# Top MLP of the DLRM tower: first layer of batch half 0 moved into the last pipeline steps, with new PSUM banks and SBUF homes for its activations

A Trainium2 kernel in raw Bass, reviewed for correctness before it was run.

## The reference

~~~python
import numpy as np
import jax
import jax.numpy as jnp
def _softmax(x, axis=-1):
    return jax.nn.softmax(x, axis=axis)
def _gelu(x):
    return jax.nn.gelu(x, approximate=True)
def _silu(x):
    return jax.nn.silu(x)
def _sigmoid(x):
    return jax.nn.sigmoid(x)
def _layernorm(x, axis=-1, eps=1e-05):
    m = jnp.mean(x, axis=axis, keepdims=True)
    v = jnp.var(x, axis=axis, keepdims=True)
    return (x - m) / jnp.sqrt(v + eps)
def _scatter_add(tgt, idx, src, axis=0):
    return tgt.at[idx].add(src)
def _segment_sum(src, seg, n):
    return jax.ops.segment_sum(src, seg, n)
kernel_name = 'mk_dlrm_tower_d1_rec_r8_7e53a9'
def setup_inputs(seed: int=0):
    np.random.seed(seed)
    _w = jnp.asarray
    def _rec_inputs():
        import jax
        import jax.numpy as jnp
        _tk = jax.random.key(seed)
        dense_ctx = jax.random.normal(jax.random.fold_in(_tk, 190), (1024, 16), jnp.float32)
        ids = jnp.stack([jax.random.randint(jax.random.fold_in(_tk, 200 + f), (1024,), 0, v, jnp.int32) for f, v in enumerate([1250, 1000, 1000, 12500, 12500, 1250, 1000, 12500, 12500, 1250, 125000, 1000, 1250, 125000, 1250, 125000, 1250, 125000, 125000, 125000, 1000, 1000, 12500, 1000, 1250, 1250, 1000, 12500, 1000, 1000, 125000, 1250])], axis=1)
        tbl_0 = 0.05 * jax.random.normal(jax.random.fold_in(_tk, 500 + 0), (1250, 16), jnp.float32)
        tbl_1 = 0.05 * jax.random.normal(jax.random.fold_in(_tk, 500 + 1), (1000, 16), jnp.float32)
        tbl_2 = 0.05 * jax.random.normal(jax.random.fold_in(_tk, 500 + 2), (1000, 16), jnp.float32)
        tbl_3 = 0.05 * jax.random.normal(jax.random.fold_in(_tk, 500 + 3), (12500, 16), jnp.float32)
        tbl_4 = 0.05 * jax.random.normal(jax.random.fold_in(_tk, 500 + 4), (12500, 16), jnp.float32)
        tbl_5 = 0.05 * jax.random.normal(jax.random.fold_in(_tk, 500 + 5), (1250, 16), jnp.float32)
        tbl_6 = 0.05 * jax.random.normal(jax.random.fold_in(_tk, 500 + 6), (1000, 16), jnp.float32)
        tbl_7 = 0.05 * jax.random.normal(jax.random.fold_in(_tk, 500 + 7), (12500, 16), jnp.float32)
        tbl_8 = 0.05 * jax.random.normal(jax.random.fold_in(_tk, 500 + 8), (12500, 16), jnp.float32)
        tbl_9 = 0.05 * jax.random.normal(jax.random.fold_in(_tk, 500 + 9), (1250, 16), jnp.float32)
        tbl_10 = 0.05 * jax.random.normal(jax.random.fold_in(_tk, 500 + 10), (125000, 16), jnp.float32)
        tbl_11 = 0.05 * jax.random.normal(jax.random.fold_in(_tk, 500 + 11), (1000, 16), jnp.float32)
        tbl_12 = 0.05 * jax.random.normal(jax.random.fold_in(_tk, 500 + 12), (1250, 16), jnp.float32)
        tbl_13 = 0.05 * jax.random.normal(jax.random.fold_in(_tk, 500 + 13), (125000, 16), jnp.float32)
        tbl_14 = 0.05 * jax.random.normal(jax.random.fold_in(_tk, 500 + 14), (1250, 16), jnp.float32)
        tbl_15 = 0.05 * jax.random.normal(jax.random.fold_in(_tk, 500 + 15), (125000, 16), jnp.float32)
        tbl_16 = 0.05 * jax.random.normal(jax.random.fold_in(_tk, 500 + 16), (1250, 16), jnp.float32)
        tbl_17 = 0.05 * jax.random.normal(jax.random.fold_in(_tk, 500 + 17), (125000, 16), jnp.float32)
        tbl_18 = 0.05 * jax.random.normal(jax.random.fold_in(_tk, 500 + 18), (125000, 16), jnp.float32)
        tbl_19 = 0.05 * jax.random.normal(jax.random.fold_in(_tk, 500 + 19), (125000, 16), jnp.float32)
        tbl_20 = 0.05 * jax.random.normal(jax.random.fold_in(_tk, 500 + 20), (1000, 16), jnp.float32)
        tbl_21 = 0.05 * jax.random.normal(jax.random.fold_in(_tk, 500 + 21), (1000, 16), jnp.float32)
        tbl_22 = 0.05 * jax.random.normal(jax.random.fold_in(_tk, 500 + 22), (12500, 16), jnp.float32)
        tbl_23 = 0.05 * jax.random.normal(jax.random.fold_in(_tk, 500 + 23), (1000, 16), jnp.float32)
        tbl_24 = 0.05 * jax.random.normal(jax.random.fold_in(_tk, 500 + 24), (1250, 16), jnp.float32)
        tbl_25 = 0.05 * jax.random.normal(jax.random.fold_in(_tk, 500 + 25), (1250, 16), jnp.float32)
        tbl_26 = 0.05 * jax.random.normal(jax.random.fold_in(_tk, 500 + 26), (1000, 16), jnp.float32)
        tbl_27 = 0.05 * jax.random.normal(jax.random.fold_in(_tk, 500 + 27), (12500, 16), jnp.float32)
        tbl_28 = 0.05 * jax.random.normal(jax.random.fold_in(_tk, 500 + 28), (1000, 16), jnp.float32)
        tbl_29 = 0.05 * jax.random.normal(jax.random.fold_in(_tk, 500 + 29), (1000, 16), jnp.float32)
        tbl_30 = 0.05 * jax.random.normal(jax.random.fold_in(_tk, 500 + 30), (125000, 16), jnp.float32)
        tbl_31 = 0.05 * jax.random.normal(jax.random.fold_in(_tk, 500 + 31), (1250, 16), jnp.float32)
        _rk = jax.random.fold_in(_tk, 7)
        W_top1 = 0.0693375 * jax.random.normal(jax.random.fold_in(_tk, 801), (208, 512), jnp.float32)
        W_top2 = 0.0441942 * jax.random.normal(jax.random.fold_in(_tk, 802), (512, 256), jnp.float32)
        W_top3 = 0.0625 * jax.random.normal(jax.random.fold_in(_tk, 803), (256, 1), jnp.float32)
        b_top1 = jnp.zeros((512,), jnp.float32)
        b_top2 = jnp.zeros((256,), jnp.float32)
        return (dense_ctx, ids, tbl_0, tbl_1, tbl_2, tbl_3, tbl_4, tbl_5, tbl_6, tbl_7, tbl_8, tbl_9, tbl_10, tbl_11, tbl_12, tbl_13, tbl_14, tbl_15, tbl_16, tbl_17, tbl_18, tbl_19, tbl_20, tbl_21, tbl_22, tbl_23, tbl_24, tbl_25, tbl_26, tbl_27, tbl_28, tbl_29, tbl_30, tbl_31, W_top1, b_top1, W_top2, b_top2, W_top3)
    dense_ctx, ids, tbl_0, tbl_1, tbl_2, tbl_3, tbl_4, tbl_5, tbl_6, tbl_7, tbl_8, tbl_9, tbl_10, tbl_11, tbl_12, tbl_13, tbl_14, tbl_15, tbl_16, tbl_17, tbl_18, tbl_19, tbl_20, tbl_21, tbl_22, tbl_23, tbl_24, tbl_25, tbl_26, tbl_27, tbl_28, tbl_29, tbl_30, tbl_31, W_top1, b_top1, W_top2, b_top2, W_top3 = _rec_inputs()
    def _L0_rec_setup():
        import jax, jax.numpy as jnp
        import numpy as np
        B, M, D = (2048, 32, 16)
        LAYERS = [64, 64, 64]
        key = jax.random.key(seed)
        ks = jax.random.split(key, 4)
        inp = {'embeddings': jax.random.normal(ks[0], (B, M, D), dtype=jnp.float32)}
        hk_1 = M
        for i, hk in enumerate(LAYERS):
            scale = (2.0 / (M * hk_1 + hk)) ** 0.5
            inp[f'W{i}'] = jax.random.normal(ks[i + 1], (M, hk_1, hk), dtype=jnp.float32) * scale
            hk_1 = hk
        return inp
    _L0_rec_all = _L0_rec_setup()
    _L0_rec_in = {k: v for k, v in _L0_rec_all.items() if k in ('W0', 'W1', 'W2')}
    del _L0_rec_all
    return {'dense_ctx': dense_ctx, 'ids': ids, 'tbl_0': tbl_0, 'tbl_1': tbl_1, 'tbl_2': tbl_2, 'tbl_3': tbl_3, 'tbl_4': tbl_4, 'tbl_5': tbl_5, 'tbl_6': tbl_6, 'tbl_7': tbl_7, 'tbl_8': tbl_8, 'tbl_9': tbl_9, 'tbl_10': tbl_10, 'tbl_11': tbl_11, 'tbl_12': tbl_12, 'tbl_13': tbl_13, 'tbl_14': tbl_14, 'tbl_15': tbl_15, 'tbl_16': tbl_16, 'tbl_17': tbl_17, 'tbl_18': tbl_18, 'tbl_19': tbl_19, 'tbl_20': tbl_20, 'tbl_21': tbl_21, 'tbl_22': tbl_22, 'tbl_23': tbl_23, 'tbl_24': tbl_24, 'tbl_25': tbl_25, 'tbl_26': tbl_26, 'tbl_27': tbl_27, 'tbl_28': tbl_28, 'tbl_29': tbl_29, 'tbl_30': tbl_30, 'tbl_31': tbl_31, 'W_top1': W_top1, 'b_top1': b_top1, 'W_top2': W_top2, 'b_top2': b_top2, 'W_top3': W_top3, 'L0_rec_W0': _L0_rec_in['W0'], 'L0_rec_W1': _L0_rec_in['W1'], 'L0_rec_W2': _L0_rec_in['W2']}
def reference(dense_ctx, ids, tbl_0, tbl_1, tbl_2, tbl_3, tbl_4, tbl_5, tbl_6, tbl_7, tbl_8, tbl_9, tbl_10, tbl_11, tbl_12, tbl_13, tbl_14, tbl_15, tbl_16, tbl_17, tbl_18, tbl_19, tbl_20, tbl_21, tbl_22, tbl_23, tbl_24, tbl_25, tbl_26, tbl_27, tbl_28, tbl_29, tbl_30, tbl_31, W_top1, b_top1, W_top2, b_top2, W_top3, L0_rec_W0, L0_rec_W1, L0_rec_W2):
    import jax
    import jax.numpy as jnp
    def _L0_rec_ref(embeddings, W0, W1, W2):
        import jax, jax.numpy as jnp
        import numpy as np
        B, M, D = (2048, 32, 16)
        LAYERS = [64, 64, 64]
        x0 = embeddings
        xk = x0
        outs = []
        for W in (W0, W1, W2):
            xk = jax.nn.relu(jnp.einsum('bmd,bhd,mhk->bkd', x0, xk, W))
            outs.append(jnp.sum(xk, axis=2))
        return jnp.concatenate(outs, axis=1)
    e = jnp.stack([tbl_0[ids[:, 0]], tbl_1[ids[:, 1]], tbl_2[ids[:, 2]], tbl_3[ids[:, 3]], tbl_4[ids[:, 4]], tbl_5[ids[:, 5]], tbl_6[ids[:, 6]], tbl_7[ids[:, 7]], tbl_8[ids[:, 8]], tbl_9[ids[:, 9]], tbl_10[ids[:, 10]], tbl_11[ids[:, 11]], tbl_12[ids[:, 12]], tbl_13[ids[:, 13]], tbl_14[ids[:, 14]], tbl_15[ids[:, 15]], tbl_16[ids[:, 16]], tbl_17[ids[:, 17]], tbl_18[ids[:, 18]], tbl_19[ids[:, 19]], tbl_20[ids[:, 20]], tbl_21[ids[:, 21]], tbl_22[ids[:, 22]], tbl_23[ids[:, 23]], tbl_24[ids[:, 24]], tbl_25[ids[:, 25]], tbl_26[ids[:, 26]], tbl_27[ids[:, 27]], tbl_28[ids[:, 28]], tbl_29[ids[:, 29]], tbl_30[ids[:, 30]], tbl_31[ids[:, 31]]], axis=1)
    z = _L0_rec_ref(e, L0_rec_W0, L0_rec_W1, L0_rec_W2)
    z = z.reshape(z.shape[0], -1)
    h = jnp.concatenate([z, dense_ctx], axis=1)
    h = jnp.maximum(h @ W_top1 + b_top1, 0.0)
    h = jnp.maximum(h @ W_top2 + b_top2, 0.0)
    y = h @ W_top3
    return y
_drawn_inputs = setup_inputs
def setup_inputs(seed=0):
    import zlib
    import numpy as np
    out = dict(_drawn_inputs(seed))
    spreads = {'b_top1': (0.0, 2.0), 'b_top2': (0.0, 0.8)}
    factors = {'tbl_0': 8.0,
     'tbl_1': 8.0,
     'tbl_2': 8.0,
     'tbl_3': 8.0,
     'tbl_4': 8.0,
     'tbl_5': 8.0,
     'tbl_6': 8.0,
     'tbl_7': 8.0,
     'tbl_8': 8.0,
     'tbl_9': 8.0,
     'tbl_10': 8.0,
     'tbl_11': 8.0,
     'tbl_12': 8.0,
     'tbl_13': 8.0,
     'tbl_14': 8.0,
     'tbl_15': 8.0,
     'tbl_16': 8.0,
     'tbl_17': 8.0,
     'tbl_18': 8.0,
     'tbl_19': 8.0,
     'tbl_20': 8.0,
     'tbl_21': 8.0,
     'tbl_22': 8.0,
     'tbl_23': 8.0,
     'tbl_24': 8.0,
     'tbl_25': 8.0,
     'tbl_26': 8.0,
     'tbl_27': 8.0,
     'tbl_28': 8.0,
     'tbl_29': 8.0,
     'tbl_30': 8.0,
     'tbl_31': 8.0,
     'L0_rec_W0': 3.631,
     'L0_rec_W1': 8.0,
     'L0_rec_W2': 8.0,
     'dense_ctx': 7.422}
    for name, (base, spread) in spreads.items():
        noise = np.random.default_rng([zlib.crc32(name.encode()), seed]).standard_normal(out[name].shape)
        drawn = base * np.exp(spread * noise) if base else spread * noise
        out[name] = jnp.asarray(drawn.astype(out[name].dtype))
    for name, factor in factors.items():
        out[name] = (out[name] * factor).astype(out[name].dtype)
    return out
~~~

## The kernel before

This version passed the check below.

~~~python
from contextlib import ExitStack
import numpy as np
import concourse.bass as bass
from concourse import mybir
F32 = mybir.dt.float32
I32 = mybir.dt.int32
ALU = mybir.AluOpType
ACT = mybir.ActivationFunctionType
SUMS = 5
BATCH, FIELDS, DIM, HID = 1024, 32, 16, 64
P128 = 128
QUAD = 32
TILES = BATCH // P128
DPP = 4
PPT = DIM // DPP
PAIRS = TILES * PPT
COLS = DPP * P128
CHUNK = COLS // 2
ROT = P128 // FIELDS
L1_FULL = FIELDS // 2 // ROT
L1_TILES = L1_FULL + 1
WHEEL = FIELDS + FIELDS // 2
DVE_PAIRS = 3
MT = FIELDS // 4
GROUP = 4
GROUPS = 2 * MT // GROUP
TPC = FIELDS // PPT
TOP1, TOP2 = 512, 256
M1, M2 = TOP1 // P128, TOP2 // P128
PICKED = 12
SPREAD = 125
WARM = (26, 8, 11, 4, 5, 30)
HALF = BATCH // 2
def small_tables(sizes):
    return sorted((n for n in range(FIELDS) if sizes[n] <= 10 * SPREAD and sizes[n] % SPREAD == 0),
                  key=lambda n: sizes[n])[:PICKED]
def build_program(nc, dense_t, ids, ids_picked, tables, w0_fwd, w0_bwd, w1_cin, w2_cin,
                  w_top1, b_top1, w_top2, b_top2, w_top3, y_out):
    ctx = ExitStack()
    with ctx:
        def sb(name, shape, dt=F32):
            return ctx.enter_context(nc.sbuf_tensor(name, shape, dt))
        def pb(name, shape):
            return ctx.enter_context(nc.psum_tensor(name, shape, F32))
        def sem(name):
            return ctx.enter_context(nc.semaphore(name))
        ids_sb = sb("ids_sb", [P128, FIELDS], I32)
        rows = sb("rows", [P128, FIELDS, DIM])
        ids0_sb = sb("ids0_sb", [P128, FIELDS], I32)
        rows0 = sb("rows0", [P128, FIELDS, DIM])
        ids_wide = sb("ids_wide", [SPREAD, PICKED, P128], I32)
        rows4 = sb("rows4", [P128, DIM, 4, FIELDS])
        ident = sb("ident", [P128, P128])
        x4 = sb("x4", [P128, 2, COLS])
        rot = sb("rot", [P128, 2, L1_TILES, COLS])
        z1 = sb("z1", [P128, 2, L1_TILES, COLS])
        xb = sb("xb", [P128, PPT, MT, COLS])
        z = sb("z", [P128, 2, 2, GROUP, COLS])
        r12 = sb("r12", [P128, PPT, COLS])
        r3 = sb("r3", [HID, PPT, COLS])
        r = [r12[0:HID, :, :], r12[HID:P128, :, :], r3[:, :, :]]
        zacc = [sb("zacc12", [P128, COLS]), sb("zacc3", [HID, COLS])]
        zsum = [sb("zsum12", [P128, BATCH]), sb("zsum3d", [HID + DIM, BATCH])]
        w0_sb = sb("w0_sb", [P128, L1_TILES, HID])
        w0b_sb = sb("w0b_sb", [P128, L1_FULL, HID])
        w1_sb = sb("w1_sb", [P128, 2 * MT, HID])
        w2_sb = sb("w2_sb", [P128, 2 * MT, HID])
        wt1_sb = sb("wt1_sb", [P128, 2, TOP1])
        wt2_sb = sb("wt2_sb", [P128, M1, TOP2])
        wt3_sb = sb("wt3_sb", [P128, M2])
        bt1_sb = sb("bt1_sb", [P128, M1])
        bt2_sb = sb("bt2_sb", [P128, M2])
        picked = small_tables([t.shape[0] for t in tables])
        chunks = [tables[n].shape[0] // SPREAD for n in picked]
        held = xb[0:SPREAD, 3, 0:4, :].rearrange("p v n -> p (v n)")
        ids_f = xb[0:SPREAD, 2, 0:PICKED // 4, :].rearrange("p v (i n) -> p (v i) n", n=P128)
        row_no = {c: xb[0:SPREAD, 1, 6 + k, 0:c] for k, c in enumerate(sorted(set(chunks)))}
        flat = [xb[0:SPREAD, 0:2, :, :].rearrange("p s v n -> p (s v n)"),
                z[0:SPREAD, :, :, :, :].rearrange("p l s g n -> p (l s g n)")]
        one_hot = []
        for i, c in enumerate(chunks):
            at = max(chunks) * P128 * (i % 4)
            one_hot.append(flat[i // 4 % 2][:, at:at + c * P128])
        picked_t = rot[:, 0, 0:2, 0:P128]
        rot0_rows = z[:, 1, :, :, :].rearrange("p s g n -> p (s g n)")[:, 0:DPP * FIELDS * (FIELDS // 2 + 1)]\
            .rearrange("p (d w) -> p d w", d=DPP)
        h1 = xb[:, 0, :, :].rearrange("p (h m) n -> p h m n", h=2)
        h2 = xb[:, 1, 0:2 * M2, :].rearrange("p (h m) n -> p h m n", h=2)
        y_sb = xb[0:1, 2, 0:2, :].rearrange("p h n -> p (h n)")
        wheel = nc.dram_tensor("wheel", (PPT, WHEEL, COLS), F32, kind="Internal").ap()
        xk = [pb(f"xk{n}", [P128, 2, COLS]) for n in (2, 3)]
        acc1 = pb("acc_l1", [P128, COLS])
        acc = [pb(f"acc_l23_{n}", [P128, COLS]) for n in range(2)]
        turned = pb("turned", [P128, COLS])
        rot0_ps = [xk[0][:, 0, :], xk[0][:, 1, :], xk[1][:, 0, :], xk[1][:, 1, :], acc[0][0:FIELDS, :]]
        h1_ps = [xk[0][:, 0, :], xk[0][:, 1, :], xk[1][:, 0, :], xk[1][:, 1, :]]
        h2_ps = [acc[0][:, :], acc[1][:, :]]
        y_ps = [turned[0:1, :], acc1[QUAD:QUAD + 1, :]]
        ids_loaded = [sem(f"ids_loaded{c}") for c in range(PPT)]
        gathered = [sem(f"gathered{c}") for c in range(PPT)]
        gather_let_go = sem("gather_let_go")
        ids0_loaded, wide_loaded = sem("ids0_loaded"), sem("wide_loaded")
        tables_loaded = sem("tables_loaded")
        gathered0 = sem("gathered0_rows")
        row_no_ready = sem("row_no_ready")
        ids_f_ready = sem("ids_f_ready")
        one_hot_ready = sem("one_hot_ready")
        picked_done = sem("picked_done")
        picked_t_clear = sem("picked_t_clear")
        picked_t_ready = sem("picked_t_ready")
        picked_turned = sem("picked_turned")
        picked_stored = sem("picked_stored")
        ident_zero, ident_ready = sem("ident_zero"), sem("ident_ready")
        cin_w_loaded = [sem("w0_loaded"), sem("w1_loaded"), sem("w2_loaded")]
        w0_ready = sem("w0_ready")
        tower_loaded = sem("tower_loaded")
        rows_spread = sem("rows_spread")
        pair_turned = sem("pair_turned")
        rot0_spread = sem("rot0_spread")
        rot0_turned = sem("rot0_turned")
        x4_ready = sem("x4_ready")
        wheel_stored = [sem(f"wheel_stored{s}") for s in range(2)]
        rot_loaded = [sem(f"rot_loaded{s}") for s in range(2)]
        xb_loaded = [sem(f"xb_loaded{s}") for s in range(PPT)]
        z1_part_ready = sem("z1_part_ready")
        z1_ready = sem("z1_ready")
        l1_done = sem("l1_done")
        z_ready = [sem("z2_ready"), sem("z3_ready")]
        z_used = [sem("z2_used"), sem("z3_used")]
        r_ready = [sem(f"r{n}_ready") for n in (1, 2, 3)]
        xk_ready = [sem("xk2_ready"), sem("xk3_ready")]
        summed = [sem("summed12"), sem("summed3")]
        h1_done, h1_ready = sem("h1_done"), sem("h1_ready")
        h2_done, h2_ready = sem("h2_done"), sem("h2_ready")
        y_done, y_ready, y_stored = sem("y_done"), sem("y_ready"), sem("y_stored")
        def wait(eng, s, value):
            if not isinstance(value, int) or value > 0:
                eng.wait_ge(s, value)
        def in_range(t):
            return not isinstance(t, int) or 0 <= t < PAIRS
        def alone(p):
            return in_range(p - 3) != in_range(p - 5)
        def steps(eng, step, last, first=0, peeled=2):
            for tile in range(first, peeled):
                for j in range(PPT):
                    step(tile, j)
            with eng.Fori(peeled, last + 1) as tile:
                for j in range(PPT):
                    step(tile, j)
            for tile in range(last + 1, TILES + 2):
                for j in range(PPT):
                    step(tile, j)
        block = ctx.enter_context(nc.Block())
        @block.sync
        def _(sp):
            def load_ids(tile, c):
                sp.dma_start(ids_sb[:, TPC * c:TPC * (c + 1)],
                             ids[bass.ts(tile, P128), TPC * c:TPC * (c + 1)]).then_inc(ids_loaded[c], 16)
            sp.dma_start(ids0_sb[:, :], ids[0:P128, :]).then_inc(ids0_loaded, 16)
            sp.dma_start(ids_wide[:, :, :],
                         bass.AP(ids_picked.tensor, 0, [[0, SPREAD], [P128, PICKED], [1, P128]])).then_inc(wide_loaded, 16)
            at = 0
            for n, c in zip(picked, chunks):
                sp.dma_start(held[:, at:at + c * DIM], tables[n].rearrange("(p c) d -> p (c d)", p=SPREAD))\
                    .then_inc(tables_loaded, 16)
                at += c * DIM
            for c in range(PPT):
                load_ids(1, c)
            sp.dma_start(w0_sb[:, 0:L1_FULL, :], w0_fwd[:, 0:L1_FULL, :]).then_inc(cin_w_loaded[0], 16)
            sp.dma_start(w0_sb[0:FIELDS, L1_FULL, :], w0_fwd[0:FIELDS, L1_FULL, :]).then_inc(cin_w_loaded[0], 16)
            sp.dma_start(w0b_sb[:, :, :], w0_bwd).then_inc(cin_w_loaded[0], 16)
            sp.dma_start(w1_sb[:, :, :], w1_cin).then_inc(cin_w_loaded[1], 16)
            sp.dma_start(w2_sb[:, :, :], w2_cin).then_inc(cin_w_loaded[2], 16)
            for dst, src in ((wt1_sb[:, 0, :], w_top1[0:P128, :]), (wt1_sb[0:HID + DIM, 1, :], w_top1[P128:, :]),
                             (wt2_sb[:, :, :], w_top2), (wt3_sb[:, :], w_top3), (bt1_sb[:, :], b_top1),
                             (bt2_sb[:, :], b_top2), (zsum[1][HID:HID + DIM, :], dense_t)):
                sp.dma_start(dst, src).then_inc(tower_loaded, 16)
            def spread_fields(t, jj):
                wait(sp, z_ready[1], GROUPS * (t - 4) + GROUPS)
                for q in range(4):
                    src = wheel[jj, q:, :]
                    src = bass.AP(src.tensor, src.offset, [[0, QUAD], [4 * COLS, MT], [1, COLS]])
                    sp.dma_start(xb[QUAD * q:QUAD * (q + 1), jj, :, :], src).then_inc(xb_loaded[jj], 16)
            def store_fields(tile, j):
                sp.wait_ge(x4_ready, PPT * tile + j + 1)
                sp.dma_start(wheel[j], x4[0:WHEEL, j % 2, :]).then_inc(wheel_stored[j % 2], 16)
            def wait_stored(tile, j):
                sp.wait_ge(wheel_stored[j % 2], 16 * (2 * tile + j // 2 + 1))
            def load_rotations(j):
                for g in range(ROT):
                    tiles = L1_TILES if g == 0 else L1_FULL
                    src = wheel[j, g:, :]
                    src = bass.AP(src.tensor, src.offset, [[COLS, FIELDS], [ROT * COLS, tiles], [1, COLS]])
                    sp.dma_start(rot[FIELDS * g:FIELDS * (g + 1), j % 2, 0:tiles, :], src)\
                        .then_inc(rot_loaded[j % 2], 16)
            def step(tile, j):
                t = PPT * tile + j
                if in_range(t - 2) and not (isinstance(t, int) and t < PPT + 2):
                    spread_fields(t - 2, (j - 2) % PPT)
                if in_range(t):
                    store_fields(tile, j)
                    wait_stored(tile, j)
                    load_rotations(j)
                c = (j + 2) % PPT
                nxt = tile + (1 if j < 2 else 2)
                if not isinstance(nxt, int) or 2 <= nxt < TILES:
                    sp.wait_ge(gathered[c], 16 * TPC * (nxt - 1))
                    load_ids(nxt, c)
            store_fields(0, 0)
            store_fields(0, 1)
            wait_stored(0, 0)
            spread_fields(0, 0)
            for t in range(1, PPT):
                wait_stored(0, t)
                load_rotations(t)
                if t + 1 < PPT:
                    store_fields(0, t + 1)
                    spread_fields(t, t)
            for c in range(2):
                sp.wait_ge(gathered[c], 16 * TPC)
                load_ids(2, c)
            sp.wait_ge(gathered[PPT - 1], 16 * TPC)
            spread_fields(PPT - 1, PPT - 1)
            steps(sp, step, TILES - 3, first=1)
            sp.wait_ge(y_ready, 2)
            sp.dma_start(y_out, y_sb).then_inc(y_stored, 16)
            sp.wait_ge(y_stored, 16)
        @block.gpsimd
        def _(pool):
            def gather(tile, c):
                pool.wait_ge(ids_loaded[c], 16 * tile)
                if not isinstance(tile, int) or tile > 1:
                    pool.wait_ge(rows_spread, PPT * tile)
                pool.sem_inc(gather_let_go, 1)
                for n in range(TPC * c, TPC * (c + 1)):
                    pool.indirect_dma_start(
                        out=rows[:, n, :], out_offset=None, in_=tables[n],
                        in_offset=bass.IndirectOffsetOnAxis(ap=ids_sb[:, n:n + 1], axis=0),
                    ).then_inc(gathered[c], 16)
            def dim_sum(n, tile, jj):
                if jj == 0:
                    return
                t = PPT * tile + jj
                out, zs = (r12, zsum[0]) if n == 0 else (r3, zsum[1][0:HID, :])
                pool.wait_ge(r_ready[n + 1], t + 1)
                wait(pool, summed[n], SUMS * tile + jj - 1)
                first = out[:, 0, :] if jj == 1 else zacc[n][:, :]
                pool.tensor_tensor(zacc[n][:, :], first, out[:, jj, :], ALU.add).then_inc(summed[n], 1)
                if jj == PPT - 1:
                    pool.wait_ge(summed[n], SUMS * tile + 3)
                    pool.tensor_tensor(zacc[n][:, 0:CHUNK], zacc[n][:, 0:CHUNK], zacc[n][:, CHUNK:COLS], ALU.add)\
                        .then_inc(summed[n], 1)
                    pool.wait_ge(summed[n], SUMS * tile + 4)
                    pool.tensor_tensor(zs[:, bass.ts(tile, P128)], zacc[n][:, 0:P128], zacc[n][:, P128:CHUNK], ALU.add)\
                        .then_inc(summed[n], 1)
            for c, numbers in row_no.items():
                pool.iota(numbers, pattern=[[1, c]], base=0, channel_multiplier=c,
                          allow_small_or_imprecise_dtypes=True).then_inc(row_no_ready, 1)
            pool.memset(picked_t, 0.0).then_inc(picked_t_clear, 1)
            pool.memset(ident[:, :], 0.0).then_inc(ident_zero, 1)
            pool.wait_ge(ident_zero, 1)
            pool.affine_select(out=ident[:, :], in_=ident[:, :], compare_op=ALU.not_equal, fill=1.0, base=0,
                               pattern=[[-1, P128]], channel_multiplier=1).then_inc(ident_ready, 1)
            pool.wait_ge(ids0_loaded, 16)
            for n in range(FIELDS):
                if n not in picked:
                    pool.indirect_dma_start(
                        out=rows0[:, n, :], out_offset=None, in_=tables[n],
                        in_offset=bass.IndirectOffsetOnAxis(ap=ids0_sb[:, n:n + 1], axis=0),
                    ).then_inc(gathered0, 16)
            def step(tile, j):
                t = PPT * tile + j - 1
                if in_range(t) and not (isinstance(t, int) and t < DVE_PAIRS):
                    slot = (j - 1) % 2
                    if isinstance(t, int) and t == DVE_PAIRS:
                        pool.wait_ge(z1_ready, 2 * DVE_PAIRS)
                    pool.wait_ge(rot_loaded[slot], 16 * ROT * (2 * tile + (j - 1) // 2 + slot))
                    pool.wait_ge(x4_ready, t + 1)
                    wait(pool, l1_done, t - 1)
                    pool.tensor_tensor(z1[:, slot, 0:L1_FULL, :],
                                       x4[:, slot, :].unsqueeze(1).broadcast_to([P128, L1_FULL, COLS]),
                                       rot[:, slot, 0:L1_FULL, :], ALU.mult).then_inc(z1_ready, 1)
                    pool.tensor_tensor(z1[0:FIELDS, slot, L1_FULL, :], x4[0:FIELDS, slot, :],
                                       rot[0:FIELDS, slot, L1_FULL, :], ALU.mult).then_inc(z1_ready, 1)
                if not isinstance(tile, int) or tile + 1 < TILES:
                    gather(tile + 1, j)
                for n in range(2):
                    lag = 4 + 2 * n
                    i, jj = tile + (j - lag) // PPT, (j - lag) % PPT
                    if not isinstance(i, int) or 0 <= i < TILES:
                        dim_sum(n, i, jj)
            steps(pool, step, TILES - 2)
        @block.scalar
        def _(act):
            def spread_rows(tile, pairs=range(PPT)):
                first = isinstance(tile, int) and tile == 0
                if first:
                    act.wait_ge(gathered0, 16 * (FIELDS - PICKED))
                    act.wait_ge(picked_stored, PICKED // 4)
                else:
                    for c in range(PPT):
                        act.wait_ge(gathered[c], 16 * TPC * tile)
                    act.wait_ge(pair_turned, PPT * tile)
                for jj in pairs:
                    dims = slice(DPP * jj, DPP * (jj + 1))
                    src = (rows0 if first else rows)[:, :, dims].rearrange("p m d -> p d m").unsqueeze(2).broadcast_to([P128, DPP, 4, FIELDS])
                    nc.scalar.activation(rows4[:, dims, :, :], src, ACT.Copy).then_inc(rows_spread, 1)
            def relu(n, tile, jj, done, done_at, sums, halves):
                act.wait_ge(done, done_at)
                wait(act, summed[n // 2], SUMS * (tile - 1) + max(jj, 1))
                if halves:
                    for c in range(2):
                        last = nc.scalar.activation(r[n][:, jj, CHUNK * c:CHUNK * (c + 1)],
                                                    sums[HID * c:HID * (c + 1), 0:CHUNK], ACT.Relu)
                else:
                    side = HID * (n - 1)
                    last = nc.scalar.activation(r[n][:, jj, :], sums[side:side + HID, :], ACT.Relu)
                last.then_inc(r_ready[n], 1)
            def spread(n, t, jj, u):
                act.wait_ge(r_ready[n], t + 1)
                wait(act, z_ready[n], GROUPS * (t - 1) + GROUPS // 2 * (u + 1))
                if u == 0:
                    for q in (0, 2):
                        last = nc.scalar.activation(xk[n][QUAD * q:QUAD * (q + 2), 0, :], r[n][:, jj, :], ACT.Copy)
                else:
                    for q in range(4):
                        k0 = QUAD * ((q + 1) % 2)
                        last = nc.scalar.activation(xk[n][QUAD * q:QUAD * (q + 1), 1, :], r[n][k0:k0 + QUAD, jj, :],
                                                    ACT.Copy)
                last.then_inc(xk_ready[n], 1)
            def to_sbuf(p, tile, j):
                slot = j % 2
                act.wait_ge(pair_turned, p + 1)
                wait(act, z1_ready, 2 * (p - 2) + 2)
                wait(act, xb_loaded[j], 16 * 4 * tile)
                nc.scalar.activation(x4[:, slot, :], turned[:, :], ACT.Copy).then_inc(x4_ready, 1)
            nc.scalar.preload_act_table(ACT.Relu)
            def step(tile, j):
                p = PPT * tile + j
                t1, t2 = p - 2, p - 4
                if in_range(t1):
                    relu(0, tile + (j - 2) // PPT, (j - 2) % PPT, l1_done, t1 + 1, acc1, True)
                    spread(0, t1, (j - 2) % PPT, 0)
                if in_range(t2):
                    spread(1, t2, j, 0)
                late = isinstance(p, int) and p == PPT
                if in_range(p) and not late:
                    to_sbuf(p, tile, j)
                if in_range(t1):
                    spread(0, t1, (j - 2) % PPT, 1)
                if in_range(t2):
                    spread(1, t2, j, 1)
                if late:
                    spread_rows(1)
                    to_sbuf(p, tile, j)
                if j == PPT - 1 and (not isinstance(tile, int) or tile + 1 < TILES):
                    spread_rows(tile + 1)
                t = p - 3
                if in_range(t):
                    relu(1, tile + (j - 3) // PPT, (j - 3) % PPT, z_used[0], GROUPS * (t + 1), acc[j % 2], alone(p))
                t = p - 5
                if in_range(t):
                    relu(2, tile + (j - 5) // PPT, (j - 5) % PPT, z_used[1], GROUPS * (t + 1), acc[j % 2], alone(p))
            def store_picked(g):
                act.wait_ge(picked_turned, g + 1)
                for i in range(4):
                    last = nc.scalar.activation(rows0[:, picked[4 * g + i], :], turned[:, QUAD * i:QUAD * i + DIM], ACT.Copy)
                last.then_inc(picked_stored, 1)
            act.wait_ge(wide_loaded, 16)
            nc.scalar.activation(ids_f[:, 4:, :], ids_wide[:, 4:, :], ACT.Copy).then_inc(ids_f_ready, 1)
            act.wait_ge(picked_t_clear, 1)
            for g in range(PICKED // 4):
                act.wait_ge(picked_done, g + 1)
                for i in range(4):
                    part = slice(QUAD * i, QUAD * i + DIM)
                    last = nc.scalar.activation(picked_t[part, g % 2, :], acc[g % 2][part, 0:P128], ACT.Copy)
                last.then_inc(picked_t_ready, 1)
                if g > 0:
                    store_picked(g - 1)
            store_picked(g)
            spread_rows(0, range(2))
            to_sbuf(0, 0, 0)
            spread_rows(0, range(2, PPT))
            to_sbuf(1, 0, 1)
            act.wait_ge(wheel_stored[0], 16)
            to_sbuf(2, 0, 2)
            relu(0, 0, 0, l1_done, 1, acc1, True)
            spread(0, 0, 0, 0)
            spread(0, 0, 0, 1)
            to_sbuf(3, 0, 3)
            relu(0, 0, 1, l1_done, 2, acc1, True)
            spread(0, 1, 1, 0)
            spread(0, 1, 1, 1)
            relu(1, 0, 0, z_used[0], GROUPS, acc[1], True)
            steps(act, step, TILES - 2, first=1, peeled=3)
            act.wait_ge(tower_loaded, 16 * 7)
            for half in range(2):
                for m in range(M1):
                    act.wait_ge(h1_done, M1 * half + m + 1)
                    nc.scalar.activation(h1[:, half, m, :], h1_ps[m], ACT.Relu, bias=bt1_sb[:, m:m + 1])\
                        .then_inc(h1_ready, 1)
            for half in range(2):
                for m in range(M2):
                    act.wait_ge(h2_done, M2 * half + m + 1)
                    nc.scalar.activation(h2[:, half, m, :], h2_ps[m], ACT.Relu, bias=bt2_sb[:, m:m + 1])\
                        .then_inc(h2_ready, 1)
            for half in range(2):
                act.wait_ge(y_done, half + 1)
                nc.scalar.activation(y_sb[:, HALF * half:HALF * (half + 1)], y_ps[half], ACT.Copy).then_inc(y_ready, 1)
        @block.vector
        def _(dve):
            dve.wait_ge(wide_loaded, 16)
            nc.vector.tensor_copy(ids_f[:, 0:4, :], ids_wide[:, 0:4, :]).then_inc(ids_f_ready, 1)
            dve.wait_ge(ids_f_ready, 2)
            dve.wait_ge(row_no_ready, len(row_no))
            for i, c in enumerate(chunks):
                wait(dve, picked_done, i // 4 - 1)
                nc.vector.tensor_tensor(one_hot[i].rearrange("p (c n) -> p c n", c=c),
                                        ids_f[:, i, :].unsqueeze(1).broadcast_to([SPREAD, c, P128]),
                                        row_no[c].unsqueeze(2).broadcast_to([SPREAD, c, P128]),
                                        ALU.is_equal).then_inc(one_hot_ready, 1)
            dve.wait_ge(cin_w_loaded[0], 48)
            for lo, hi, a in ((QUAD, 2 * QUAD, 0), (2 * QUAD, P128, 0), (0, P128, 1)):
                b = L1_FULL if a else 1
                nc.vector.tensor_tensor(w0_sb[lo:hi, a:b, :], w0_sb[lo:hi, a:b, :], w0b_sb[lo:hi, a:b, :],
                                        ALU.add).then_inc(w0_ready, 1)
            def products(n, t, s, tile_s, g):
                u, v0 = g // 2, GROUP * (g % 2)
                if g == 0:
                    dve.wait_ge(xb_loaded[s], 16 * 4 * (tile_s + 1))
                if g % 2 == 0:
                    dve.wait_ge(xk_ready[n], 2 * t + u + 1)
                wait(dve, z_used[n], GROUPS * t + g - 1)
                nc.vector.tensor_tensor(z[:, n, g % 2, :, :], xb[:, s, v0:v0 + GROUP, :],
                                        xk[n][:, u, :].unsqueeze(1).broadcast_to([P128, GROUP, COLS]),
                                        ALU.mult).then_inc(z_ready[n], 1)
            def first_products(t, slot):
                dve.wait_ge(rot_loaded[slot], 16 * ROT * (t // 2 + slot))
                dve.wait_ge(x4_ready, t + 1)
                wait(dve, l1_done, t - 1)
                nc.vector.tensor_tensor(z1[:, slot, 0:L1_FULL, :],
                                        x4[:, slot, :].unsqueeze(1).broadcast_to([P128, L1_FULL, COLS]),
                                        rot[:, slot, 0:L1_FULL, :], ALU.mult).then_inc(z1_ready, 1)
                nc.vector.tensor_tensor(z1[0:FIELDS, slot, L1_FULL, :], x4[0:FIELDS, slot, :],
                                        rot[0:FIELDS, slot, L1_FULL, :], ALU.mult).then_inc(z1_ready, 1)
            def step(tile, j):
                for g in range(GROUPS):
                    for n, lag in ((0, 3), (1, 5)):
                        t = PPT * tile + j - lag
                        if in_range(t):
                            products(n, t, (j - lag) % PPT, tile + (j - lag) // PPT, g)
                    if isinstance(tile, int) and PPT * tile + j == PPT and g == 1:
                        first_products(2, 0)
            dve.wait_ge(rows_spread, 1)
            for s0, s1 in ((0, 2 * ROT), (2 * ROT, FIELDS // 2 + 1)):
                src = rows4[:, 0:DPP, 0, s0:]
                src = bass.AP(src.tensor, src.offset, [list(src.ap[0]), list(src.ap[1]), [1, s1 - s0], [1, FIELDS]])
                nc.vector.tensor_copy(rot0_rows[:, :, FIELDS * s0:FIELDS * s1].rearrange("p d (s m) -> p d s m", m=FIELDS),
                                      src).then_inc(rot0_spread, 1)
            dve.wait_ge(x4_ready, 1)
            for n in range(2):
                dve.wait_ge(rot0_turned, n + 1)
                last = nc.vector.tensor_tensor(z1[:, 0, 2 * n:2 * n + 2, :],
                                               x4[:, 0, :].unsqueeze(1).broadcast_to([P128, 2, COLS]),
                                               xk[n][:, :, :], ALU.mult)
                last.then_inc(z1_ready if n else z1_part_ready, 1)
            dve.wait_ge(rot0_turned, 3)
            nc.vector.tensor_tensor(z1[0:FIELDS, 0, L1_FULL, :], x4[0:FIELDS, 0, :], rot0_ps[L1_FULL],
                                    ALU.mult).then_inc(z1_ready, 1)
            for g in range(GROUPS):
                products(0, 0, 0, 0, g)
                if g == 1:
                    first_products(1, 1)
            steps(dve, step, TILES - 1, first=1)
        @block.tensor
        def _(pe):
            pe.wait_ge(ident_ready, 1)
            def keep_warm(count, bank):
                for _ in range(count):
                    nc.tensor.matmul(bank[:, 0:P128], ident[:, :], ident[:, :], start=True, stop=True)
            def layer1(t, slot, tiles=range(L1_TILES)):
                if tiles[0] == 0:
                    if isinstance(t, int) and t == 0:
                        pe.wait_ge(z1_part_ready, 1)
                    else:
                        pe.wait_ge(z1_ready, 2 * t + 2)
                    wait(pe, r_ready[0], t)
                for k in tiles:
                    rows_k = P128 if k < L1_FULL else FIELDS
                    for c in range(2):
                        last = nc.tensor.matmul(acc1[HID * c:HID * (c + 1), 0:CHUNK], w0_sb[0:rows_k, k, :],
                                                z1[0:rows_k, slot, k, CHUNK * c:CHUNK * (c + 1)],
                                                start=k == 0, stop=k == L1_TILES - 1)
                if tiles[-1] == L1_TILES - 1:
                    last.then_inc(l1_done, 1)
            weights = (w1_sb, w2_sb)
            def both_layers(p, bank, g):
                pe.wait_ge(z_ready[0], GROUPS * (p - 3) + g + 1)
                pe.wait_ge(z_ready[1], GROUPS * (p - 5) + g + 1)
                for v in range(GROUP):
                    k = GROUP * g + v
                    for n in range(2):
                        last = nc.tensor.matmul(acc[bank][HID * n:HID * (n + 1), :], weights[n][:, k, :],
                                                z[:, n, g % 2, v, :], start=k == 0, stop=k == 2 * MT - 1)
                        if v == GROUP - 1:
                            last.then_inc(z_used[n], 1)
            def one_layer(n, t, bank, g):
                pe.wait_ge(z_ready[n], GROUPS * t + g + 1)
                for v in range(GROUP):
                    k = GROUP * g + v
                    for c in range(2):
                        last = nc.tensor.matmul(acc[bank][HID * c:HID * (c + 1), 0:CHUNK], weights[n][:, k, :],
                                                z[:, n, g % 2, v, CHUNK * c:CHUNK * (c + 1)],
                                                start=k == 0, stop=k == 2 * MT - 1)
                last.then_inc(z_used[n], 1)
            def turn(p, j):
                pe.wait_ge(rows_spread, p + 1)
                wait(pe, x4_ready, p)
                for d in range(DPP):
                    last = nc.tensor.transpose(turned[:, P128 * d:P128 * (d + 1)],
                                               rows4[:, DPP * j + d, :, :].rearrange("p g m -> p (g m)"), ident[:, :])
                last.then_inc(pair_turned, 1)
            def step(tile, j):
                p = PPT * tile + j
                if in_range(p - 3) or in_range(p - 5):
                    wait(pe, r_ready[1], min(p - 4, PAIRS) if isinstance(p, int) else p - 4)
                    wait(pe, r_ready[2], p - 6)
                for g in range(GROUPS):
                    if isinstance(tile, int) and p < PPT + 2:
                        if g == 2:
                            layer1(p - 2, j % 2)
                    elif g < GROUPS - 1 and in_range(p - 2):
                        layer1(p - 2, j % 2, range(2 * g, min(2 * g + 2, L1_TILES)))
                    if g == GROUPS - 1 and in_range(p) and not (isinstance(p, int) and p == PPT):
                        turn(p, j)
                    if isinstance(p, int) and p == PPT + 1 and g == 1:
                        turn(PPT, 0)
                    if in_range(p - 3) and in_range(p - 5):
                        both_layers(p, j % 2, g)
                    elif in_range(p - 3):
                        one_layer(0, p - 3, j % 2, g)
                    elif in_range(p - 5):
                        one_layer(1, p - 5, j % 2, g)
            def turn_picked(g):
                pe.wait_ge(picked_t_ready, g + 1)
                wait(pe, picked_stored, g)
                nc.tensor.transpose(turned[:, 0:P128], picked_t[:, g % 2, :], ident[:, :]).then_inc(picked_turned, 1)
            keep_warm(WARM[0], acc1)
            pe.wait_ge(tables_loaded, 16 * PICKED)
            for g in range(PICKED // 4):
                group = range(4 * g, 4 * g + 4)
                pe.wait_ge(one_hot_ready, 4 * g + 4)
                wait(pe, picked_t_ready, g - 1)
                for k in range(max(chunks)):
                    for i in group:
                        if k < chunks[i]:
                            at = DIM * (sum(chunks[:i]) + k)
                            last = nc.tensor.matmul(acc[g % 2][QUAD * (i % 4):QUAD * (i % 4) + DIM, 0:P128],
                                                    held[:, at:at + DIM], one_hot[i][:, P128 * k:P128 * (k + 1)],
                                                    start=k == 0, stop=k == chunks[i] - 1)
                last.then_inc(picked_done, 1)
                if g > 0:
                    turn_picked(g - 1)
                keep_warm(WARM[g + 1], acc1)
            turn_picked(g)
            keep_warm(WARM[4], acc1)
            turn(0, 0)
            for k in range(L1_TILES):
                width = P128 if k < L1_FULL else FIELDS
                if k % 2 == 0 and k < L1_FULL:
                    pe.wait_ge(rot0_spread, k // 2 + 1)
                for d in range(DPP):
                    last = nc.tensor.transpose(rot0_ps[k][:, P128 * d:P128 * (d + 1)],
                                               rot0_rows[:, d, P128 * k:P128 * k + width], ident[:, :])
                if k % 2 == 1 or k == L1_FULL:
                    last.then_inc(rot0_turned, 1)
                if k == 1:
                    turn(1, 1)
            turn(2, 2)
            pe.wait_ge(w0_ready, 3)
            layer1(0, 0, range(2))
            pe.wait_ge(z1_ready, 2)
            layer1(0, 0, range(2, L1_TILES))
            turn(3, 3)
            keep_warm(WARM[5], acc[0])
            pe.wait_ge(cin_w_loaded[1], 16)
            pe.wait_ge(cin_w_loaded[2], 16)
            for g in range(GROUPS):
                if g == 2:
                    layer1(1, 1)
                one_layer(0, 0, 1, g)
            steps(pe, step, TILES - 1, first=1)
            pe.wait_ge(tower_loaded, 16 * 7)
            for half in range(2):
                cols = slice(HALF * half, HALF * (half + 1))
                for n in range(2):
                    pe.wait_ge(summed[n], SUMS * (TILES // 2) * (half + 1))
                for m in range(M1):
                    if half == 0:
                        pe.wait_ge(z_ready[m // 2], GROUPS * PAIRS)
                    else:
                        pe.wait_ge(h1_ready, m + 1)
                    ms = slice(P128 * m, P128 * (m + 1))
                    nc.tensor.matmul(h1_ps[m], wt1_sb[:, 0, ms], zsum[0][:, cols], start=True, stop=False)
                    nc.tensor.matmul(h1_ps[m], wt1_sb[0:HID + DIM, 1, ms], zsum[1][:, cols], start=False, stop=True)\
                        .then_inc(h1_done, 1)
            for half in range(2):
                for m in range(M2):
                    if half == 0:
                        pe.wait_ge(r_ready[2], PAIRS)
                    else:
                        pe.wait_ge(h2_ready, m + 1)
                    for k in range(M1):
                        pe.wait_ge(h1_ready, M1 * half + k + 1)
                        last = nc.tensor.matmul(h2_ps[m], wt2_sb[:, k, P128 * m:P128 * (m + 1)], h1[:, half, k, :],
                                                start=k == 0, stop=k == M1 - 1)
                    last.then_inc(h2_done, 1)
            pe.wait_ge(x4_ready, PAIRS)
            for k in range(M2):
                for half in range(2):
                    pe.wait_ge(h2_ready, M2 * half + k + 1)
                    last = nc.tensor.matmul(y_ps[half], wt3_sb[:, k:k + 1], h2[:, half, k, :], start=k == 0, stop=k == M2 - 1)
                    if k == M2 - 1:
                        last.then_inc(y_done, 1)
def rotated(w):
    m = np.arange(FIELDS)[None, :, None]
    s = np.arange(ROT)[:, None, None] + ROT * np.arange(L1_TILES)[None, None, :]
    other = (m + s) % FIELDS
    fwd = w[m, other].reshape(P128, L1_TILES, HID)
    bwd = w[other, m].reshape(P128, L1_TILES, HID)[:, :L1_FULL]
    return np.ascontiguousarray(fwd), np.ascontiguousarray(bwd)
def interleaved(w):
    q = np.arange(4)[:, None, None, None]
    hh = np.arange(QUAD)[None, :, None, None]
    u = np.arange(2)[None, None, :, None]
    v = np.arange(MT)[None, None, None, :]
    out = w[4 * v + q, QUAD * ((q + u) % 2) + hh]
    return np.ascontiguousarray(out.reshape(P128, 2 * MT, HID))
def kernel(**inputs):
    import concourse.bacc as bacc
    from concourse.bass_utils import run_bass_kernel_spmd
    a = {k: np.asarray(v) for k, v in inputs.items()}
    w0_fwd, w0_bwd = rotated(a["L0_rec_W0"])
    arrays = {
        "dense_t": np.ascontiguousarray(a["dense_ctx"].T),
        "ids": a["ids"],
        "ids_picked": np.ascontiguousarray(
            a["ids"][:P128, small_tables([a[f"tbl_{n}"].shape[0] for n in range(FIELDS)])].T),
        "w0_fwd": w0_fwd, "w0_bwd": w0_bwd,
        "w1_cin": interleaved(a["L0_rec_W1"]), "w2_cin": interleaved(a["L0_rec_W2"]),
        "w_top1": a["W_top1"],
        "b_top1": np.ascontiguousarray(a["b_top1"].reshape(M1, P128).T),
        "w_top2": np.ascontiguousarray(a["W_top2"].reshape(M1, P128, TOP2).transpose(1, 0, 2)),
        "b_top2": np.ascontiguousarray(a["b_top2"].reshape(M2, P128).T),
        "w_top3": np.ascontiguousarray(a["W_top3"].reshape(M2, P128).T),
    }
    for n in range(FIELDS):
        arrays[f"tbl_{n}"] = a[f"tbl_{n}"]
    nc = bacc.Bacc("TRN2", target_bir_lowering=False, num_devices=1)
    aps = {k: nc.dram_tensor(k, v.shape, mybir.dt.from_np(v.dtype), kind="ExternalInput").ap()
           for k, v in arrays.items()}
    y = nc.dram_tensor("y", (1, BATCH), F32, kind="ExternalOutput").ap()
    build_program(nc, aps["dense_t"], aps["ids"], aps["ids_picked"], [aps[f"tbl_{n}"] for n in range(FIELDS)],
                  aps["w0_fwd"], aps["w0_bwd"], aps["w1_cin"], aps["w2_cin"], aps["w_top1"],
                  aps["b_top1"], aps["w_top2"], aps["b_top2"], aps["w_top3"], y)
    result = run_bass_kernel_spmd(nc, [arrays], core_ids=[0])
    return result.results[0]["y"].reshape(BATCH, 1)
~~~

## The change

The first top-layer matmuls for batch half 0 need only the pooled sums of tiles 0 to 3, so they are issued inside the draining steps of the main pipeline (pairs 34, 35 and 36) instead of after it. They use `turned` and `acc1`, which are idle by then. Half 0's second layer then runs ahead of half 1's first layer, so ScalarE evacuation and TensorE work overlap. The hidden activations move from `xb` to `rot` and `z1`, which are free earlier.

~~~diff
--- before.py
+++ after.py
@@ -83,20 +83,21 @@
             one_hot.append(flat[i // 4 % 2][:, at:at + c * P128])
         picked_t = rot[:, 0, 0:2, 0:P128]
         rot0_rows = z[:, 1, :, :, :].rearrange("p s g n -> p (s g n)")[:, 0:DPP * FIELDS * (FIELDS // 2 + 1)]\
             .rearrange("p (d w) -> p d w", d=DPP)
-        h1 = xb[:, 0, :, :].rearrange("p (h m) n -> p h m n", h=2)
-        h2 = xb[:, 1, 0:2 * M2, :].rearrange("p (h m) n -> p h m n", h=2)
+        h1 = rot[:, :, 0:M1, :]
+        h2 = z1[:, :, 0:M2, :]
         y_sb = xb[0:1, 2, 0:2, :].rearrange("p h n -> p (h n)")
         wheel = nc.dram_tensor("wheel", (PPT, WHEEL, COLS), F32, kind="Internal").ap()
         xk = [pb(f"xk{n}", [P128, 2, COLS]) for n in (2, 3)]
         acc1 = pb("acc_l1", [P128, COLS])
         acc = [pb(f"acc_l23_{n}", [P128, COLS]) for n in range(2)]
         turned = pb("turned", [P128, COLS])
         rot0_ps = [xk[0][:, 0, :], xk[0][:, 1, :], xk[1][:, 0, :], xk[1][:, 1, :], acc[0][0:FIELDS, :]]
-        h1_ps = [xk[0][:, 0, :], xk[0][:, 1, :], xk[1][:, 0, :], xk[1][:, 1, :]]
-        h2_ps = [acc[0][:, :], acc[1][:, :]]
-        y_ps = [turned[0:1, :], acc1[QUAD:QUAD + 1, :]]
+        h1_ps = [[turned[:, :], acc1[:, :], turned[:, :], acc1[:, :]],
+                 [xk[1][:, 0, :], xk[1][:, 1, :], acc[0][:, :], acc[1][:, :]]]
+        h2_ps = [[xk[0][:, 0, :], xk[0][:, 1, :]], [turned[:, :], acc1[:, :]]]
+        y_ps = [xk[0][0:1, 0, :], xk[0][QUAD:QUAD + 1, 1, :]]
         ids_loaded = [sem(f"ids_loaded{c}") for c in range(PPT)]
         gathered = [sem(f"gathered{c}") for c in range(PPT)]
         gather_let_go = sem("gather_let_go")
         ids0_loaded, wide_loaded = sem("ids0_loaded"), sem("wide_loaded")
@@ -139,8 +140,10 @@
         def in_range(t):
             return not isinstance(t, int) or 0 <= t < PAIRS
         def alone(p):
             return in_range(p - 3) != in_range(p - 5)
+        def tower1_parts(p):
+            return {PAIRS + 2: (0, 1), PAIRS + 3: (2,), PAIRS + 4: (3,)}.get(p, ()) if isinstance(p, int) else ()
         def steps(eng, step, last, first=0, peeled=2):
             for tile in range(first, peeled):
                 for j in range(PPT):
                     step(tile, j)
@@ -333,8 +336,15 @@
                 act.wait_ge(pair_turned, p + 1)
                 wait(act, z1_ready, 2 * (p - 2) + 2)
                 wait(act, xb_loaded[j], 16 * 4 * tile)
                 nc.scalar.activation(x4[:, slot, :], turned[:, :], ACT.Copy).then_inc(x4_ready, 1)
+            def tower1_relu(half, m):
+                if half == 0 and m == 0:
+                    act.wait_ge(tower_loaded, 16 * 7)
+                    act.wait_ge(z1_ready, 2 * PAIRS)
+                act.wait_ge(h1_done, M1 * half + m + 1)
+                nc.scalar.activation(h1[:, half, m, :], h1_ps[half][m], ACT.Relu, bias=bt1_sb[:, m:m + 1])\
+                    .then_inc(h1_ready, 1)
             nc.scalar.preload_act_table(ACT.Relu)
             def step(tile, j):
                 p = PPT * tile + j
                 t1, t2 = p - 2, p - 4
@@ -354,8 +364,10 @@
                     spread_rows(1)
                     to_sbuf(p, tile, j)
                 if j == PPT - 1 and (not isinstance(tile, int) or tile + 1 < TILES):
                     spread_rows(tile + 1)
+                for m in tower1_parts(p):
+                    tower1_relu(0, m)
                 t = p - 3
                 if in_range(t):
                     relu(1, tile + (j - 3) // PPT, (j - 3) % PPT, z_used[0], GROUPS * (t + 1), acc[j % 2], alone(p))
                 t = p - 5
@@ -392,18 +404,15 @@
             spread(0, 1, 1, 0)
             spread(0, 1, 1, 1)
             relu(1, 0, 0, z_used[0], GROUPS, acc[1], True)
             steps(act, step, TILES - 2, first=1, peeled=3)
-            act.wait_ge(tower_loaded, 16 * 7)
             for half in range(2):
-                for m in range(M1):
-                    act.wait_ge(h1_done, M1 * half + m + 1)
-                    nc.scalar.activation(h1[:, half, m, :], h1_ps[m], ACT.Relu, bias=bt1_sb[:, m:m + 1])\
-                        .then_inc(h1_ready, 1)
-            for half in range(2):
+                if half == 1:
+                    for m in range(M1):
+                        tower1_relu(half, m)
                 for m in range(M2):
                     act.wait_ge(h2_done, M2 * half + m + 1)
-                    nc.scalar.activation(h2[:, half, m, :], h2_ps[m], ACT.Relu, bias=bt2_sb[:, m:m + 1])\
+                    nc.scalar.activation(h2[:, half, m, :], h2_ps[half][m], ACT.Relu, bias=bt2_sb[:, m:m + 1])\
                         .then_inc(h2_ready, 1)
             for half in range(2):
                 act.wait_ge(y_done, half + 1)
                 nc.scalar.activation(y_sb[:, HALF * half:HALF * (half + 1)], y_ps[half], ACT.Copy).then_inc(y_ready, 1)
@@ -474,8 +483,38 @@
             steps(dve, step, TILES - 1, first=1)
         @block.tensor
         def _(pe):
             pe.wait_ge(ident_ready, 1)
+            def tower1(half, m):
+                if m == 0:
+                    if half == 0:
+                        pe.wait_ge(tower_loaded, 16 * 7)
+                    for n in range(2):
+                        pe.wait_ge(summed[n], SUMS * (TILES // 2) * (half + 1))
+                if half == 0:
+                    if m == 0:
+                        pe.wait_ge(x4_ready, PAIRS)
+                    elif m == 1:
+                        pe.wait_ge(r_ready[0], PAIRS)
+                    else:
+                        pe.wait_ge(h1_ready, m - 1)
+                elif m == 0:
+                    pe.wait_ge(z_ready[1], GROUPS * PAIRS)
+                    pe.wait_ge(r_ready[2], PAIRS)
+                cols = slice(HALF * half, HALF * (half + 1))
+                ms = slice(P128 * m, P128 * (m + 1))
+                nc.tensor.matmul(h1_ps[half][m], wt1_sb[:, 0, ms], zsum[0][:, cols], start=True, stop=False)
+                nc.tensor.matmul(h1_ps[half][m], wt1_sb[0:HID + DIM, 1, ms], zsum[1][:, cols], start=False, stop=True)\
+                    .then_inc(h1_done, 1)
+            def tower2(half):
+                if half == 0:
+                    pe.wait_ge(z_ready[0], GROUPS * PAIRS)
+                for m in range(M2):
+                    for k in range(M1):
+                        pe.wait_ge(h1_ready, M1 * half + k + 1)
+                        last = nc.tensor.matmul(h2_ps[half][m], wt2_sb[:, k, P128 * m:P128 * (m + 1)], h1[:, half, k, :],
+                                                start=k == 0, stop=k == M1 - 1)
+                    last.then_inc(h2_done, 1)
             def keep_warm(count, bank):
                 for _ in range(count):
                     nc.tensor.matmul(bank[:, 0:P128], ident[:, :], ident[:, :], start=True, stop=True)
             def layer1(t, slot, tiles=range(L1_TILES)):
@@ -540,8 +579,10 @@
                     elif in_range(p - 3):
                         one_layer(0, p - 3, j % 2, g)
                     elif in_range(p - 5):
                         one_layer(1, p - 5, j % 2, g)
+                    if 0 < g <= len(tower1_parts(p)):
+                        tower1(0, tower1_parts(p)[g - 1])
             def turn_picked(g):
                 pe.wait_ge(picked_t_ready, g + 1)
                 wait(pe, picked_stored, g)
                 nc.tensor.transpose(turned[:, 0:P128], picked_t[:, g % 2, :], ident[:, :]).then_inc(picked_turned, 1)
@@ -589,34 +630,12 @@
                 if g == 2:
                     layer1(1, 1)
                 one_layer(0, 0, 1, g)
             steps(pe, step, TILES - 1, first=1)
-            pe.wait_ge(tower_loaded, 16 * 7)
-            for half in range(2):
-                cols = slice(HALF * half, HALF * (half + 1))
-                for n in range(2):
-                    pe.wait_ge(summed[n], SUMS * (TILES // 2) * (half + 1))
-                for m in range(M1):
-                    if half == 0:
-                        pe.wait_ge(z_ready[m // 2], GROUPS * PAIRS)
-                    else:
-                        pe.wait_ge(h1_ready, m + 1)
-                    ms = slice(P128 * m, P128 * (m + 1))
-                    nc.tensor.matmul(h1_ps[m], wt1_sb[:, 0, ms], zsum[0][:, cols], start=True, stop=False)
-                    nc.tensor.matmul(h1_ps[m], wt1_sb[0:HID + DIM, 1, ms], zsum[1][:, cols], start=False, stop=True)\
-                        .then_inc(h1_done, 1)
-            for half in range(2):
-                for m in range(M2):
-                    if half == 0:
-                        pe.wait_ge(r_ready[2], PAIRS)
-                    else:
-                        pe.wait_ge(h2_ready, m + 1)
-                    for k in range(M1):
-                        pe.wait_ge(h1_ready, M1 * half + k + 1)
-                        last = nc.tensor.matmul(h2_ps[m], wt2_sb[:, k, P128 * m:P128 * (m + 1)], h1[:, half, k, :],
-                                                start=k == 0, stop=k == M1 - 1)
-                    last.then_inc(h2_done, 1)
-            pe.wait_ge(x4_ready, PAIRS)
+            tower2(0)
+            for m in range(M1):
+                tower1(1, m)
+            tower2(1)
             for k in range(M2):
                 for half in range(2):
                     pe.wait_ge(h2_ready, M2 * half + k + 1)
                     last = nc.tensor.matmul(y_ps[half], wt3_sb[:, k:k + 1], h2[:, half, k, :], start=k == 0, stop=k == M2 - 1)
~~~

## The check

The check is the build for the chip, then a run in the instruction-level simulator with its race detector on. The run must end, and the outputs must be finite and agree with the reference within bounds. The ways it can end:

A. it passes
B. a data race: two accesses to the same memory (SBUF, PSUM or DRAM) that nothing orders, a PSUM bank conflict among them
C. a semaphore race: a wait that different increments can meet, or an increment or clear that is not ordered with a wait and can change what the wait sees
D. deadlock or hang: instructions wait on each other for ever, whether the build finds the cycle, the simulator stops, or the run times out
E. NaN or inf turns up in an output or on the way
F. wrong values: finite, but they differ from the reference by more than the check allows
G. a read of memory that was never written or still holds another tile's data, or an access out of bounds
H. the build refuses the kernel: no space, an operand or instruction that the hardware rules do not allow, or a check of the builder such as low-precision accumulation
I. the chip stops the program with an error

## The review, before the run

Numbers used: PAIRS = 32, GROUPS = 4, M1 = 4, M2 = 2, SUMS = 5. `tower1_parts` fires at p = 34 (m = 0, 1), p = 35 (m = 2) and p = 36 (m = 3). On PE and ACT these steps are unrolled Python iterations (tiles 8 and 9). Inside `Fori`, p is not an int and the tuple is empty.

**`turned` and `acc1` as `h1_ps[0]` (highest risk, each used twice).**
- m = 0 waits `x4_ready` ≥ 32, so ACT's last `to_sbuf(31)` has read `turned`. The last `turn` is p = 31.
- m = 1 waits `r_ready[0]` ≥ 32, which is ACT's `relu(0, …)` of pair 31 at p = 33. `layer1` does not run at p = 34, because p − 2 = 32 is out of range.
- m = 2 reuses `turned` after `h1_ready` ≥ 1, and m = 3 reuses `acc1` after `h1_ready` ≥ 2. Those are exactly the two evacuations.
- These groups sit between the groups of `both_layers`, whose accumulation is in `acc[0]` or `acc[1]`. The PSUM page of the Trainium skill says a starting matmul clears written-bits only in its own bank, so the open sums survive.

**Deadlock in the interleaved steps.**
- ACT at p = 34 runs `spread(1, 30)`, which needs `z_ready[1]` ≥ 120. DVE gives that once PE has finished g = 1 of p = 34.
- PE's `tower1(0, 0)` after g = 1 waits only on older work: `tower_loaded`, `summed` ≥ 20 and `x4_ready`. `tower1(0, 1)` needs ACT's p = 33.
- ACT then waits `h1_done` ≥ 1 and ≥ 2, from PE g = 1 and g = 2 of the same step, before `relu(1, 31)` waits `z_used[0]` ≥ 128.
- PE at p = 35 opens with `r_ready[1]` ≥ 31 and `r_ready[2]` ≥ 29, both from ACT p = 33. Its m = 2 needs `h1_ready` ≥ 1 from ACT p = 34.
- At p = 36 PE needs `r_ready[1]` ≥ 32 and `r_ready[2]` ≥ 30, both from ACT p = 34. ACT p = 36 needs `h1_done` ≥ 4 from PE g = 1. No cycle exists.

**`h1` in `rot`.** The last DMA into `rot` is pair 31, and its last reader is Pool's pair 31 product. `act.wait_ge(z1_ready, 2 * PAIRS)` needs 64. Pairs 0 to 2 give 6 from DVE (pair 0's first product goes to `z1_part_ready`), and pairs 3 to 31 give 58 from Pool. Reaching 64 therefore needs both final Pool products. Half 1 follows in ACT order.

**`h2` in `z1`.** Pool's writes are covered by the same wait. PE's reads are covered by `l1_done` ≥ 32, which ACT took at p = 33.

**`h2_ps[0]` in `xk[0]`.** `tower2(0)` waits `z_ready[0]` ≥ 128, so DVE has finished its reads and ACT's spreads precede them.

**`h1_ps[1]` in `xk[1]` and `acc`.** `z_ready[1]` ≥ 128 frees `xk[1]`. `r_ready[2]` ≥ 32 frees both `acc` banks, since `relu(2, 30)` reads `acc[1]` and `relu(2, 31)` reads `acc[0]`. The `relu(1, 31)` read is covered by `r_ready[1]` ≥ 32 at p = 36.

**`h2_ps[1]` in `turned` and `acc1`.** `tower2(1)` starts after `h1_ready` ≥ 5, past both half-0 evacuations.

**`y_ps` in `xk[0]`.** Half 0 writes bank 0 after `h2_ready` ≥ 1. Half 1 writes bank 1 after `h2_ready` ≥ 3, and ACT read that bank at count 2. ACT reads `y_ps[0]` while PE may write `y_ps[1]`, which is another bank.

**Counts.** `h1_done` and `h1_ready` reach 8; `h2_done` and `h2_ready` reach 4. Each has one incrementing engine, and ACT's order (h1 half 0, h2 half 0, h1 half 1, h2 half 1) matches PE's.

**Pooled sums.** Each tile adds 5 serialised increments, so 20 covers columns 0 to 511 and 40 covers all. Pool's later writes land in other columns of `zsum`.

**Other.** `y_sb` still lies in `xb` slot 2, and `y_done` follows `z_ready[1]` ≥ 128. `tower_loaded` ≥ 112 is all seven loads, on PE and ACT. Shapes stay [128, 512], `h1[:, half, m, :]` and `h2[:, half, m, :]` index correctly, and the arithmetic order is unchanged.

The place deserving least trust is the double use of `turned` and `acc1` at p = 34 to 36, where bank reuse and cross-engine progress meet. The counts close it.

Chances: A 93%, B 3%, C 0.5%, D 1.5%, E 0.3%, F 0.8%, G 0.4%, H 0.4%, I 0.1%.
Forecast: A.

## The result

The version passed the check.

## Why

The run shows that this version builds, ends, raises no race and agrees with the reference. Which waits carry that result comes from reading the code. No version with a wait left out was run.

**`turned` and `acc1`, each used twice for half 0.** The first use of `turned` waits `pe.wait_ge(x4_ready, PAIRS)`, so the copy of pair 31 has left the bank. The first use of `acc1` waits `pe.wait_ge(r_ready[0], PAIRS)`, which follows the last layer-1 evacuation. The second uses wait `pe.wait_ge(h1_ready, m - 1)`: 1 for m = 2 and 2 for m = 3, the evacuations of m = 0 and m = 1. A threshold of m - 2 would give 0 and 1, and at m = 2 TensorE could overwrite `turned` while ScalarE still reads it (not run). At m = 3 the order would still come from `r_ready[1]` ≥ 32 at the opening of p = 36.

**Open accumulations.** At p = 34 the new groups fall between the groups of `both_layers`. At p = 35 and 36 they fall between those of `one_layer(1, …)`, because p - 3 is out of range. Either way the open sums lie in `acc[0]` or `acc[1]`, and the new starts in `turned` or `acc1`. The Trainium skill's PSUM page says a starting matmul clears written-bits only in its own bank and the quadrants it writes. A tower group started in the bank of an open sum would have made that sum wrong (not run).

**Progress.** Both engines take their trips from `tower1_parts`.
- On ScalarE at p = 34, the code order is `spread(1, 30, …)`, then `tower1_relu(0, 0)` and `tower1_relu(0, 1)`, then `relu(1, …)` of pair 31.
- On TensorE, m = 0 and m = 1 follow groups 1 and 2 of p = 34, and neither waits for anything from ScalarE's p = 34.
- TensorE opens p = 36 with `r_ready[1]` ≥ 32, which that `relu` supplies.

Had ScalarE evacuated m = 3 already at p = 34, it would have waited for a matmul of p = 36 while standing before the `relu` that p = 36 needs: a deadlock (not run).

**`h1` in `rot`, `h2` in `z1`.** `act.wait_ge(z1_ready, 2 * PAIRS)` asks for 64. DVE gives 2 for each of pairs 0 to 2, since the first product of pair 0 counts on `z1_part_ready`. Pool gives 58 for pairs 3 to 31. The last readers of `rot` and last writers of `z1` have then finished. TensorE's reads of `z1` are covered by `l1_done` ≥ 32, which ScalarE took at p = 33.

**Later banks.**
- `tower2(0)` writes `xk[0]` after `z_ready[0]` ≥ 128, when DVE has finished reading it.
- `tower1(1, 0)` waits `z_ready[1]` ≥ 128 and `r_ready[2]` ≥ 32, which free `xk[1]` and both `acc` banks.
- `tower2(1)` returns to `turned` and `acc1` after `h1_ready` ≥ 5, past all four half-0 evacuations.

**Pooled sums.** Each tile adds 5 to each `summed` semaphore. A count of 20 covers tiles 0 to 3, exactly columns 0 to 511 read by half 0, while Pool writes later columns. For half 1 the count is 40, and a lower threshold there could let TensorE read columns not yet written (not run).

Some of these waits repeat an order that others already give: TensorE's opening wait `r_ready[1]` ≥ 30 at p = 34 comes after ScalarE's copy of pair 31 and after ScalarE's wait for `summed[0]` ≥ 31. Whether the change saves time is not settled; no timing is shown.

## On a chip

No run on a chip is shown. The Trainium skill's PSUM page says that two engines in one bank and quadrant at once raise a collision error there and that colliding reads return wrong data, so the bank hand-offs at p = 34 to 36 rest on the semaphores counted above, which the simulator's race detector did not fault. Accuracy and speed on silicon are left open, as nothing shown measures them.

## The review in hindsight

The forecast of A was right. Two steps decided it. One matched each second use of `turned` and `acc1` to the exact evacuation count ("m = 2 reuses `turned` after `h1_ready` ≥ 1, and m = 3 reuses `acc1` after `h1_ready` ≥ 2"). The other followed ScalarE and TensorE through p = 34, 35 and 36 with semaphore values. The count of 64 on `z1_ready`, with the pair-0 exception, and `l1_done` ≥ 32 for TensorE's reads of `z1` closed the move of `h1` and `h2`.

One statement is too broad: "These groups sit between the groups of `both_layers`". That holds only at p = 34. At p = 35 and 36, p - 3 is 32 and 33, so the branch taken is `one_layer(1, …)`. The conclusion stands, because that function also accumulates only in `acc[j % 2]`.

## What to carry to other kernels

When work moves from after a pipeline into its draining steps, list the last reader and last writer of every bank and buffer it takes over, and check that the wait count reaches at least that instruction. For a bank used twice, match the second use to the evacuation of the first by number. Follow the engines step by step to see that no chain of waits leads back to its own start; a chain can pass through a third engine, as it can through VectorE here. Also check that a new starting matmul is not in the bank and quadrant of an accumulation still open, since on trn2 its start clears the written-bits there.
